# A change to a kernel

A Trainium2 kernel in Tile for eight cores. Each change is traced through the code before it is run; then its result is given, and at the end why.

## The reference

~~~python
import numpy as np
import jax
import jax.numpy as jnp
def _softmax(x, axis=-1):
    return jax.nn.softmax(x, axis=axis)
def _gelu(x):
    return jax.nn.gelu(x, approximate=True)
def _silu(x):
    return jax.nn.silu(x)
def _sigmoid(x):
    return jax.nn.sigmoid(x)
def _layernorm(x, axis=-1, eps=1e-05):
    m = jnp.mean(x, axis=axis, keepdims=True)
    v = jnp.var(x, axis=axis, keepdims=True)
    return (x - m) / jnp.sqrt(v + eps)
def _scatter_add(tgt, idx, src, axis=0):
    return tgt.at[idx].add(src)
def _segment_sum(src, seg, n):
    return jax.ops.segment_sum(src, seg, n)
kernel_name = 'mk_adaln_ffn_d1_seqx_r8_42eab4'
def setup_float32(seed: int=0):
    np.random.seed(seed)
    _w = jnp.asarray
    def _rec_inputs():
        import jax
        import jax.numpy as jnp
        _rk = jax.random.key(0)
        x = -0.000125 + 0.9999 * jax.random.normal(jax.random.fold_in(_rk, 1), (64, 32, 512), jnp.float32)
        _lenS = 32 - jax.random.randint(jax.random.fold_in(_rk, 7), (64,), 0, max(1, 32 // 4) + 1, jnp.int32)
        _lenS2 = 32 - jax.random.randint(jax.random.fold_in(_rk, 8), (64,), 0, max(1, 32 // 4) + 1, jnp.int32)
        cond_128 = 0.0061147 + 1.02565 * jax.random.normal(jax.random.fold_in(_rk, 11), (64, 128), jnp.float32)
        return (x, cond_128)
    x, cond_128 = _rec_inputs()
    def _L0_cond_setup():
        import jax, jax.numpy as jnp
        import numpy as np
        K = 8
        T = 1.0
        D_EMBD = 128
        IN_C = 32
        OUT_C = 32
        BS = 32
        H = 512
        HID = 128
        key = jax.random.key(0)
        ks = jax.random.split(key, 10)
        s = lambda fan_in: 1.0 / np.sqrt(fan_in)
        return {'x': jax.random.normal(ks[0], (BS, IN_C, H), dtype=jnp.float32), 'embedding': jax.random.normal(ks[1], (BS, D_EMBD), dtype=jnp.float32), 'W0': jax.random.normal(ks[2], (D_EMBD, HID), dtype=jnp.float32) * s(D_EMBD), 'b0': jnp.zeros((HID,), dtype=jnp.float32), 'W1': jax.random.normal(ks[3], (HID, HID), dtype=jnp.float32) * s(HID), 'b1': jnp.zeros((HID,), dtype=jnp.float32), 'W2': jax.random.normal(ks[4], (HID, K), dtype=jnp.float32) * s(HID), 'b2': jnp.zeros((K,), dtype=jnp.float32), 'weight': jax.random.normal(ks[5], (K, OUT_C, IN_C, 1), dtype=jnp.float32) * s(IN_C), 'bias_k': jax.random.normal(ks[6], (K, OUT_C), dtype=jnp.float32) * 0.1}
    _L0_cond_all = _L0_cond_setup()
    _L0_cond_in = {k: v for k, v in _L0_cond_all.items() if k in ('W0', 'b0', 'W1', 'b1', 'W2', 'b2', 'weight', 'bias_k')}
    del _L0_cond_all
    def _L0_ffn_setup():
        import jax, jax.numpy as jnp
        import numpy as np
        HID, INT, LAT, NE, K = (512, 1024, 256, 8, 2)
        LN_EPS = 1e-05
        def _layernorm(x, gamma, beta):
            mu = jnp.mean(x, axis=-1, keepdims=True)
            var = jnp.var(x, axis=-1, keepdims=True)
            return (x - mu) * jax.lax.rsqrt(var + LN_EPS) * gamma + beta
        key = jax.random.key(0)
        ks = jax.random.split(key, 8)
        s = lambda d: 1.0 / np.sqrt(d)
        return {'hidden_states': jax.random.normal(ks[0], (4, 256, HID), jnp.float32), 'gate_w': jax.random.normal(ks[1], (HID, NE), jnp.float32) * s(HID), 'up_w': jax.random.normal(ks[2], (HID, INT), jnp.float32) * s(HID), 'down_w': jax.random.normal(ks[3], (INT, HID), jnp.float32) * s(INT), 'fc1_w': jax.random.normal(ks[4], (HID, LAT), jnp.float32) * s(HID), 'fc2_w': jax.random.normal(ks[5], (LAT, HID), jnp.float32) * s(LAT), 'expert_w': jax.random.normal(ks[6], (LAT, LAT), jnp.float32), 'ln_gamma': jnp.ones((HID,), jnp.float32), 'ln_beta': jnp.zeros((HID,), jnp.float32)}
    _L0_ffn_all = _L0_ffn_setup()
    _L0_ffn_in = {k: v for k, v in _L0_ffn_all.items() if k in ('gate_w', 'up_w', 'down_w', 'fc1_w', 'fc2_w', 'expert_w', 'ln_gamma', 'ln_beta')}
    del _L0_ffn_all
    return {'x': x, 'cond_128': cond_128, 'L0_cond_W0': _L0_cond_in['W0'], 'L0_cond_b0': _L0_cond_in['b0'], 'L0_cond_W1': _L0_cond_in['W1'], 'L0_cond_b1': _L0_cond_in['b1'], 'L0_cond_W2': _L0_cond_in['W2'], 'L0_cond_b2': _L0_cond_in['b2'], 'L0_cond_weight': _L0_cond_in['weight'], 'L0_cond_bias_k': _L0_cond_in['bias_k'], 'L0_ffn_gate_w': _L0_ffn_in['gate_w'], 'L0_ffn_up_w': _L0_ffn_in['up_w'], 'L0_ffn_down_w': _L0_ffn_in['down_w'], 'L0_ffn_fc1_w': _L0_ffn_in['fc1_w'], 'L0_ffn_fc2_w': _L0_ffn_in['fc2_w'], 'L0_ffn_expert_w': _L0_ffn_in['expert_w'], 'L0_ffn_ln_gamma': _L0_ffn_in['ln_gamma'], 'L0_ffn_ln_beta': _L0_ffn_in['ln_beta']}
def reference_float32(x, cond_128, L0_cond_W0, L0_cond_b0, L0_cond_W1, L0_cond_b1, L0_cond_W2, L0_cond_b2, L0_cond_weight, L0_cond_bias_k, L0_ffn_gate_w, L0_ffn_up_w, L0_ffn_down_w, L0_ffn_fc1_w, L0_ffn_fc2_w, L0_ffn_expert_w, L0_ffn_ln_gamma, L0_ffn_ln_beta):
    import jax
    import jax.numpy as jnp
    def _L0_cond_ref(x, embedding, W0, b0, W1, b1, W2, b2, weight, bias_k):
        import jax, jax.numpy as jnp
        import numpy as np
        K = 8
        T = 1.0
        D_EMBD = 128
        IN_C = 32
        OUT_C = 32
        BS = 32
        H = 512
        HID = 128
        h = jax.nn.gelu(embedding @ W0 + b0, approximate=False)
        h = jax.nn.gelu(h @ W1 + b1, approximate=False)
        att = jax.nn.softmax((h @ W2 + b2) / T, axis=-1)
        agg_w = jnp.einsum('bk,koi->boi', att, weight[..., 0])
        agg_b = att @ bias_k
        out = jnp.einsum('boi,bih->boh', agg_w, x) + agg_b[:, :, None]
        return out
    def _L0_ffn_ref(hidden_states, gate_w, up_w, down_w, fc1_w, fc2_w, expert_w, ln_gamma, ln_beta):
        import jax, jax.numpy as jnp
        import numpy as np
        HID, INT, LAT, NE, K = (512, 1024, 256, 8, 2)
        LN_EPS = 1e-05
        def _layernorm(x, gamma, beta):
            mu = jnp.mean(x, axis=-1, keepdims=True)
            var = jnp.var(x, axis=-1, keepdims=True)
            return (x - mu) * jax.lax.rsqrt(var + LN_EPS) * gamma + beta
        logits = jnp.einsum('bsh,he->bse', hidden_states, gate_w)
        routing_weights, selected_experts = jax.lax.top_k(logits, K)
        h = jax.nn.relu(jnp.einsum('bsh,hi->bsi', hidden_states, up_w)) ** 2
        shared_out = jnp.einsum('bsi,ih->bsh', h, down_w)
        x_latent = jnp.einsum('bsh,hl->bsl', hidden_states, fc1_w)
        expert_out = jnp.einsum('bsl,lm->bsm', x_latent, expert_w)
        moe_out = expert_out * jnp.sum(routing_weights, axis=-1, keepdims=True)
        routed_out = jnp.einsum('bsl,lh->bsh', moe_out, fc2_w)
        return _layernorm(shared_out + routed_out, ln_gamma, ln_beta)
    x = x + _L0_ffn_ref(_L0_cond_ref(x, cond_128, L0_cond_W0, L0_cond_b0, L0_cond_W1, L0_cond_b1, L0_cond_W2, L0_cond_b2, L0_cond_weight, L0_cond_bias_k), L0_ffn_gate_w, L0_ffn_up_w, L0_ffn_down_w, L0_ffn_fc1_w, L0_ffn_fc2_w, L0_ffn_expert_w, L0_ffn_ln_gamma, L0_ffn_ln_beta)
    return x
_drawn_inputs = setup_float32
def setup_float32(seed=0):
    import zlib
    import numpy as np
    out = dict(_drawn_inputs(seed))
    spreads = {'L0_cond_b0': (0.0, 0.1),
     'L0_cond_b1': (0.0, 0.1),
     'L0_cond_b2': (0.0, 0.1),
     'L0_ffn_ln_gamma': (1.0, 0.2),
     'L0_ffn_ln_beta': (0.0, 0.1)}
    factors = {}
    for name, (base, spread) in spreads.items():
        noise = np.random.default_rng([zlib.crc32(name.encode()), seed]).standard_normal(out[name].shape)
        drawn = base * np.exp(spread * noise) if base else spread * noise
        out[name] = jnp.asarray(drawn.astype(out[name].dtype))
    for name, factor in factors.items():
        out[name] = (out[name] * factor).astype(out[name].dtype)
    return out
def setup_inputs():
    return {k: jnp.asarray(v).astype(jnp.bfloat16) for k, v in setup_float32(0).items()}
def reference(**inputs):
    out = reference_float32(**{k: v.astype(jnp.float32) for k, v in inputs.items()})
    return jax.tree.map(lambda v: v.astype(jnp.bfloat16), out)
~~~

## The kernel

This version passes the check below.

~~~python
import concourse.bass as bass
import concourse.tile as tile
from concourse import mybir
from concourse.libnrt import (
    PhysicalAddress,
    get_dma_mask_from_physical,
    logical_to_physical_core_id,
)
BF = mybir.dt.bfloat16
F32 = mybir.dt.float32
ALU = mybir.AluOpType
ACTF = mybir.ActivationFunctionType
AX = mybir.AxisListType
EPS = 1e-5
ARMS = 256
GROUPS = ((1, 2), (4, 5), (3, 6, 7))
def input_shard_spec() -> dict[str, tuple]:
    eight = ("core_a", "core_b", "hbm")
    return {"x": (eight, None, None), "cond_128": (eight, None)}
def _root(arm):
    lg = arm.logical - arm.logical % 8
    phys = logical_to_physical_core_id(lg, arm.node_id_4, trn_type="TRN2")
    mask = get_dma_mask_from_physical(int(arm) % 128, phys)
    return PhysicalAddress.from_phys(phys), mask
def _arriving(ranks):
    p0 = logical_to_physical_core_id(0, 0, trn_type="TRN2")
    masks = [get_dma_mask_from_physical(logical_to_physical_core_id(k, 0, trn_type="TRN2"), p0) for k in ranks]
    return sum(bin(m).count("1") for m in masks)
def kernel(tc: tile.TileContext, ins: dict, outs: list) -> None:
    nc = tc.nc
    with (
        tc.tile_pool(name="w", bufs=1) as wp,
        tc.tile_pool(name="s", bufs=1) as sp,
        tc.tile_pool(name="ps_a", bufs=2, space=bass.MemoryType.PSUM) as ps_a,
        tc.tile_pool(name="ps_u", bufs=4, space=bass.MemoryType.PSUM) as ps_u,
        tc.tile_pool(name="ps_z", bufs=2, space=bass.MemoryType.PSUM) as ps_z,
        nc.allow_non_contiguous_dma(reason="small transposed loads"),
        nc.allow_low_precision("bf16 operands of matmuls"),
        tc.manual_schedule(),
    ):
        _body(tc, nc, ins, outs[0], wp, sp, ps_a, ps_u, ps_z)
def _body(tc, nc, ins, out, wp, sp, ps_a, ps_u, ps_z):
    x, cond = ins["x"], ins["cond_128"]
    POOL, SP, ACT = mybir.EngineType.Pool, mybir.EngineType.SP, mybir.EngineType.Activation
    pe, act, dve, pool = nc.tensor, nc.scalar, nc.vector, nc.gpsimd
    recv = [wp.tile([128, 8, 512], BF, name=f"recv{t}") for t in range(2)]
    outsb = [wp.tile([128, 512], BF, name=f"outsb{t}") for t in range(2)]
    condT = sp.tile([128, 8], BF, name="condT")
    w0 = sp.tile([128, 128], BF, name="w0")
    w1 = sp.tile([128, 128], BF, name="w1")
    w2 = sp.tile([128, 8], BF, name="w2")
    b0 = sp.tile([128, 1], BF, name="b0")
    b1 = sp.tile([128, 1], BF, name="b1")
    b2 = sp.tile([1, 8], BF, name="b2")
    wk = sp.tile([128, 2, 32], BF, name="wk")
    bk = sp.tile([8, 32], BF, name="bk")
    gw = sp.tile([128, 4, 8], BF, name="gw")
    x_sb = wp.tile([128, 2, 512], BF, name="x_sb")
    fc1 = wp.tile([128, 4, 256], BF, name="fc1")
    ew = wp.tile([128, 2, 256], BF, name="ew")
    fc2 = wp.tile([128, 2, 512], BF, name="fc2")
    up = [wp.tile([128, 4, 512], BF, name=f"up{i}") for i in range(2)]
    dn = [wp.tile([128, 4, 512], BF, name=f"dn{i}") for i in range(2)]
    gam = wp.tile([128, 512], BF, name="gam")
    bet = wp.tile([128, 512], BF, name="bet")
    ident = sp.tile([128, 128], BF, name="ident")
    warm = sp.tile([128, 512], BF, name="warm")
    sel4 = sp.tile([128, 4], BF, name="sel4")
    selb = sp.tile([8, 8, 128], BF, name="selb")
    onerow = sp.tile([1, 128], BF, name="onerow")
    epst = sp.tile([128, 1], F32, name="epst")
    dum = sp.tile([128, 1], F32, name="dum")
    nc.sync.dma_start(out=condT[:], in_=cond[:, :].rearrange("b d -> d b"))
    act.dma_start(out=w0[:], in_=ins["L0_cond_W0"][:, :])
    pool.dma_start(out=b0[:], in_=ins["L0_cond_b0"][:].rearrange("(p o) -> p o", o=1))
    dve.memset(warm[:], 0.0)
    dve.memset(epst[:], EPS)
    dve.memset(ident[:], 1.0)
    dve.memset(sel4[:], 1.0)
    dve.memset(onerow[:], 1.0)
    dve.memset(selb[:], 1.0)
    nc.sync.dma_start(out=w1[:], in_=ins["L0_cond_W1"][:, :])
    act.dma_start(out=w2[:], in_=ins["L0_cond_W2"][:, :])
    pool.dma_start(out=b1[:], in_=ins["L0_cond_b1"][:].rearrange("(p o) -> p o", o=1))
    act.dma_start(out=wk[:], in_=ins["L0_cond_weight"][:, :, :, :].rearrange("(c k) o i u -> (k o) c (i u)", c=2))
    nc.sync.dma_start(out=x_sb[:], in_=x[:, :, :].rearrange("(g b) i h -> (b i) g h", g=2))
    act.activation(out=dum[:], in_=epst[:], func=ACTF.Gelu)
    pool.dma_start(out=b2[:], in_=ins["L0_cond_b2"][:].rearrange("(o k) -> o k", o=1))
    pool.affine_select(out=ident[:], in_=ident[:], pattern=[[-1, 128]], compare_op=ALU.is_equal,
                       fill=0.0, base=0, channel_multiplier=1)
    pool.affine_select(out=sel4[:], in_=sel4[:], pattern=[[-32, 4]], compare_op=ALU.is_equal,
                       fill=0.0, base=0, channel_multiplier=1)
    pool.affine_select(out=selb[:], in_=selb[:], pattern=[[-1, 8], [0, 128]], compare_op=ALU.is_equal,
                       fill=0.0, base=0, channel_multiplier=1)
    pool.dma_start(out=bk[:], in_=ins["L0_cond_bias_k"][:, :])
    pool.dma_start(out=gw[:], in_=ins["L0_ffn_gate_w"][:, :].rearrange("(j p) e -> p j e", p=128))
    pool.dma_start(out=gam[:], in_=ins["L0_ffn_ln_gamma"][:].partition_broadcast(128))
    pool.dma_start(out=bet[:], in_=ins["L0_ffn_ln_beta"][:].partition_broadcast(128))
    nc.sync.dma_start(out=ew[:], in_=ins["L0_ffn_expert_w"][:, :].rearrange("(j p) m -> p j m", p=128))
    nc.sync.dma_start(out=fc2[:], in_=ins["L0_ffn_fc2_w"][:, :].rearrange("(j p) m -> p j m", p=128))
    upv = ins["L0_ffn_up_w"][:, :].rearrange("(j p) m -> p j m", p=128)
    for i in range(2):
        nc.sync.dma_start(out=up[i][:], in_=upv[:, :, i * 512:(i + 1) * 512])
    nc.sync.dma_start(out=fc1[:], in_=ins["L0_ffn_fc1_w"][:, :].rearrange("(j p) m -> p j m", p=128))
    dnv = ins["L0_ffn_down_w"][:, :].rearrange("(i j p) m -> i p j m", p=128, i=2)
    for i in range(2):
        nc.sync.dma_start(out=dn[i][:], in_=dnv[i])
    wz = ps_z.tile([128, 512], F32, name="z")
    def dummy(n, count=1):
        for _ in range(count):
            pe.matmul(wz[:, :n], lhsT=warm[:, :128], rhs=warm[:, :n], start=True, stop=True)
    dummy(256, 9)
    h1p = ps_a.tile([128, 8], F32, name="a")
    pe.matmul(h1p[:], lhsT=w0[:], rhs=condT[:], start=True, stop=True)
    h1 = sp.tile([128, 8], BF, name="h1")
    act.activation(out=h1[:], in_=h1p[:], func=ACTF.Gelu, bias=b0[:, 0:1])
    dummy(128, 4)
    h2p = ps_a.tile([128, 8], F32, name="a")
    pe.matmul(h2p[:], lhsT=w1[:], rhs=h1[:], start=True, stop=True)
    h2 = sp.tile([128, 8, 32], BF, name="h2")
    act.activation(out=h2[:], in_=h2p[:].unsqueeze(2).to_broadcast([128, 8, 32]), func=ACTF.Gelu, bias=b1[:, 0:1])
    act.activation(out=dum[:], in_=epst[:], func=ACTF.Exp)
    wkr = sp.tile([128, 2, 4, 32], BF, name="wkr")
    dve.tensor_copy(out=wkr[:], in_=wk[:].unsqueeze(2).to_broadcast([128, 2, 4, 32]))
    wtp = ps_u.tile([128, 8, 32], F32, name="u")
    for c in range(2):
        pe.matmul(wtp[:, 4 * c:4 * c + 4, :].rearrange("p k o -> p (k o)"),
                  lhsT=wkr[:, c].rearrange("p b i -> p (b i)"), rhs=ident[:],
                  start=True, stop=True, skip_group_check=True)
    wt = sp.tile([128, 32, 8], BF, name="wt")
    dve.tensor_copy(out=wt[:].rearrange("p o k -> p k o"), in_=wtp[:])
    dummy(128, 2)
    lg = ps_a.tile([128, 2, 8], F32, name="a")
    for g in range(2):
        pe.matmul(lg[:, g, :], lhsT=h2[:, 4 * g:4 * g + 4, :].rearrange("p b i -> p (b i)"), rhs=w2[:],
                  start=True, stop=False, skip_group_check=True)
        pe.matmul(lg[:, g, :], lhsT=onerow[:], rhs=b2[:], start=False, stop=True, skip_group_check=True)
    mx = sp.tile([128, 2], F32, name="mx")
    dve.tensor_reduce(out=mx[:], in_=lg[:], axis=AX.X, op=ALU.max, negate=True)
    es = sp.tile([128, 2, 8], F32, name="es")
    sm = sp.tile([128, 2], F32, name="smx")
    for g in range(2):
        act.activation(out=es[:, g, :], in_=lg[:, g, :], func=ACTF.Exp, bias=mx[:, g:g + 1], accum_out=sm[:, g:g + 1])
    et = sp.tile([128, 2, 256], BF, name="et")
    etp = ps_u.tile([128, 2, 256], F32, name="u")
    for mj in range(2):
        for lj in range(2):
            pe.matmul(etp[:, mj, lj * 128:(lj + 1) * 128], lhsT=ew[:, lj, mj * 128:(mj + 1) * 128],
                      rhs=ident[:], start=True, stop=True, skip_group_check=True)
    act.copy(out=et[:], in_=etp[:])
    rs = sp.tile([128, 2], F32, name="rs")
    dve.reciprocal(out=rs[:], in_=sm[:])
    att = sp.tile([128, 2, 8], BF, name="att")
    dve.tensor_tensor(out=att[:], in0=es[:], in1=rs[:].unsqueeze(2).to_broadcast([128, 2, 8]), op=ALU.mult)
    atp = ps_a.tile([8, 8], F32, name="a")
    for g in range(2):
        pe.matmul(atp[:, 4 * g:4 * g + 4], lhsT=att[:, g, :], rhs=sel4[:], start=True, stop=True, skip_group_check=True)
    attT = sp.tile([8, 8], BF, name="attT")
    act.copy(out=attT[:], in_=atp[:])
    ag = sp.tile([128, 2, 32], BF, name="ag")
    for g in range(2):
        pr = sp.tile([128, 32, 8], BF, name=f"pr{g}")
        dve.tensor_tensor(out=pr[:], in0=wt[:], in1=att[:, g, :].unsqueeze(1).to_broadcast([128, 32, 8]), op=ALU.mult)
        dve.tensor_reduce(out=ag[:, g, :], in_=pr[:], axis=AX.X, op=ALU.add)
    bip = ps_a.tile([8, 32], F32, name="a")
    pe.matmul(bip[:], lhsT=attT[:], rhs=bk[:], start=True, stop=True)
    bi = sp.tile([8, 32], BF, name="bi")
    act.copy(out=bi[:], in_=bip[:])
    mm = wp.tile([128, 2, 512], BF, name="mm")
    for lj in range(2):
        mp = ps_u.tile([128, 512], F32, name="u")
        for mj in range(2):
            pe.matmul(mp[:], lhsT=et[:, mj, lj * 128:(lj + 1) * 128], rhs=fc2[:, mj, :], start=mj == 0, stop=mj == 1)
        if lj == 0:
            bbp = ps_a.tile([128, 256], F32, name="a")
            for b in range(8):
                pe.matmul(bbp[:, b * 32:(b + 1) * 32], lhsT=selb[:, b, :], rhs=bi[:], start=True, stop=True,
                          skip_group_check=True)
            bb = sp.tile([128, 2, 4, 32], F32, name="bb")
            act.copy(out=bb[:].rearrange("p g b o -> p (g b o)"), in_=bbp[:])
        act.copy(out=mm[:, lj, :], in_=mp[:])
    act.activation(out=dum[:], in_=epst[:], func=ACTF.Sqrt)
    xcT = wp.tile([128, 4, 2, 4, 32], BF, name="xcT")
    xps = [ps_u.tile([128, 4, 2, 32], F32, name="u") for _ in range(4)]
    for g in range(2):
        for j in range(4):
            for b in range(4):
                pe.matmul(xps[b][:, j, g, :], lhsT=x_sb[32 * b:32 * b + 32, g, j * 128:(j + 1) * 128],
                          rhs=ag[32 * b:32 * b + 32, g, :], start=True, stop=True, skip_group_check=True)
    for b in range(4):
        dve.tensor_tensor(out=xcT[:, :, :, b, :], in0=xps[b][:],
                          in1=bb[:, :, b, :].unsqueeze(1).to_broadcast([128, 4, 2, 32]), op=ALU.add)
    xcT = xcT[:].rearrange("p j g b o -> p j (g b o)")
    gp = ps_a.tile([128, 2, 8], F32, name="a")
    for t in range(2):
        for j in range(4):
            pe.matmul(gp[:, t, :], lhsT=xcT[:, j, t * 128:(t + 1) * 128], rhs=gw[:, j, :],
                      start=j == 0, stop=j == 3, skip_group_check=True)
    gs = sp.tile([128, 2, 8], F32, name="gs")
    act.copy(out=gs[:], in_=gp[:])
    top = sp.tile([128, 2, 8], F32, name="top")
    rw = sp.tile([128, 2], F32, name="rw")
    rwr = sp.tile([128, 2, 128], BF, name="rwr")
    for t in range(2):
        dve.max(out=top[:, t, :], in_=gs[:, t, :])
    dve.tensor_tensor(out=rw[:], in0=top[:, :, 0], in1=top[:, :, 1], op=ALU.add)
    dve.tensor_copy(out=rwr[:], in_=rw[:].unsqueeze(2).to_broadcast([128, 2, 128]))
    r2 = wp.tile([128, 8, 256], BF, name="r2")
    rb = sp.tile([128, 256], F32, name="rb")
    for cc in range(4):
        u = ps_u.tile([128, 2, 256], F32, name="u")
        for c2 in range(2):
            c = cc * 2 + c2
            for j in range(4):
                pe.matmul(u[:, c2, :], lhsT=up[c // 4][:, j, (c % 4) * 128:(c % 4 + 1) * 128],
                          rhs=xcT[:, j, :], start=j == 0, stop=j == 3, skip_group_check=True)
        r1 = sp.tile([128, 2, 256], BF, name=f"r1_{cc}")
        act.activation(out=r1[:], in_=u[:], func=ACTF.Relu)
        dve.tensor_tensor(out=r2[:, 2 * cc:2 * cc + 2, :], in0=r1[:], in1=r1[:], op=ALU.mult)
        if cc == 1:
            rbp = ps_a.tile([128, 256], F32, name="a")
            for t in range(2):
                pe.matmul(rbp[:, t * 128:(t + 1) * 128], lhsT=rwr[:, t, :], rhs=ident[:], start=True, stop=True,
                          skip_group_check=True)
            act.copy(out=rb[:], in_=rbp[:])
    xl = wp.tile([128, 2, 256], BF, name="xl")
    xlp = ps_u.tile([128, 2, 256], F32, name="u")
    for l in range(2):
        for j in range(4):
            pe.matmul(xlp[:, l, :], lhsT=fc1[:, j, l * 128:(l + 1) * 128], rhs=xcT[:, j, :],
                      start=j == 0, stop=j == 3, skip_group_check=True)
    dve.tensor_tensor(out=xl[:], in0=xlp[:], in1=rb[:].unsqueeze(1).to_broadcast([128, 2, 256]), op=ALU.mult)
    xb = wp.tile([128, 2, 512], F32, name="xb")
    pool.tensor_tensor(out=xb[:], in0=x_sb[:], in1=bet[:].unsqueeze(1).to_broadcast([128, 2, 512]), op=ALU.add)
    ov = out[:, :, :].rearrange("b i h -> (b i) h").rearrange("(r t p) h -> t p r h", t=2, p=128)
    with tc.collective(replica_groups=[list(range(8))], shared_outs=[recv[0][:], recv[1][:]],
                       sems=2 * len(GROUPS)) as cc_:
        for t in range(2):
            z = ps_z.tile([128, 512], F32, name="z")
            for c in range(8):
                pe.matmul(z[:], lhsT=r2[:, c, t * 128:(t + 1) * 128], rhs=dn[c // 4][:, c % 4, :],
                          start=c == 0, stop=False)
            for l in range(2):
                pe.matmul(z[:], lhsT=xl[:, l, t * 128:(t + 1) * 128], rhs=mm[:, l, :], start=False, stop=l == 1)
            st = sp.tile([128, 6], F32, name=f"st{t}")
            dve.bn_stats(out=st[:], in_=z[:])
            mv = sp.tile([128, 2], F32, name=f"mv{t}")
            dve.bn_aggr(out=mv[:], in_=st[:])
            sd = sp.tile([128, 1], F32, name=f"sd{t}")
            act.activation(out=sd[:], in_=mv[:, 1:2], func=ACTF.Sqrt, bias=epst[:])
            tt = wp.tile([128, 512], F32, name=f"tt{t}")
            dve.scalar_tensor_tensor(out=tt[:], in0=z[:], scalar=mv[:, 0:1], in1=gam[:], op0=ALU.subtract, op1=ALU.mult)
            rstd = sp.tile([128, 1], F32, name=f"rstd{t}")
            dve.reciprocal(out=rstd[:], in_=sd[:])
            dve.scalar_tensor_tensor(out=outsb[t][:], in0=tt[:], scalar=rstd[:], in1=xb[:, t, :], op0=ALU.mult, op1=ALU.add)
            for arm in tc.SwitchCoreId([POOL, SP], n=ARMS):
                r = arm.logical % 8
                if r == 0:
                    nc.sync.dma_start(out=ov[t, :, 0, :], in_=outsb[t][:])
                    if t == 0:
                        cc_.wait_entry_barrier(synchronizes=[recv[0][:], recv[1][:]])
                    for q, ranks in enumerate(GROUPS):
                        cc_.wait_inc(cc_.sems[t * len(GROUPS) + q], _arriving(ranks),
                                     acquire=[recv[t][:, k, :] for k in ranks])
                        lo = ranks[0]
                        if ranks[-1] - lo == len(ranks) - 1:
                            nc.sync.dma_start(out=ov[t, :, lo:ranks[-1] + 1, :], in_=recv[t][:, lo:ranks[-1] + 1, :])
                        else:
                            nc.sync.dma_start(out=ov[t, :, 3, :], in_=recv[t][:, 3, :])
                            nc.sync.dma_start(out=ov[t, :, 6:8, :], in_=recv[t][:, 6:8, :])
                else:
                    q = [r in ranks for ranks in GROUPS].index(True)
                    pa, m = _root(arm)
                    cc_.remote_dma(recv[t][:, r, :], outsb[t][:], remote_sem=cc_.sems[t * len(GROUPS) + q],
                                   pid=pa.pnc, routing_id=pa.rid, dma_engine_mask=m)
~~~

## The check

Each version is built for the chip and then run in the instruction-level simulator with its race detector on. The run must end, and the outputs must be finite and agree with the reference within bounds. A version can fail by a data race, a semaphore race, a deadlock, NaN or inf, wrong values, a read of memory that it has not written, or a refusal by the build. The simulator fills memory that was never written with NaN and refuses most reads of bytes that still belong to an earlier tile. Tile gives a tile its slot at its first write; tiles of one tag take their slots in the order in which the code first writes them, while other ready work may be reordered; a deadlock over slots is found when the kernel is built.

## Change 1, to the kernel above

~~~diff
--- before.py
+++ after.py
@@ -41,8 +41,8 @@
         _body(tc, nc, ins, outs[0], wp, sp, ps_a, ps_u, ps_z)
 def _body(tc, nc, ins, out, wp, sp, ps_a, ps_u, ps_z):
     x, cond = ins["x"], ins["cond_128"]
-    POOL, SP, ACT = mybir.EngineType.Pool, mybir.EngineType.SP, mybir.EngineType.Activation
-    pe, act, dve, pool = nc.tensor, nc.scalar, nc.vector, nc.gpsimd
+    POOL, SP = mybir.EngineType.Pool, mybir.EngineType.SP
+    pe, act, dve, pool, sync = nc.tensor, nc.scalar, nc.vector, nc.gpsimd, nc.sync
     recv = [wp.tile([128, 8, 512], BF, name=f"recv{t}") for t in range(2)]
     outsb = [wp.tile([128, 512], BF, name=f"outsb{t}") for t in range(2)]
     condT = sp.tile([128, 8], BF, name="condT")
@@ -64,138 +64,152 @@
     gam = wp.tile([128, 512], BF, name="gam")
     bet = wp.tile([128, 512], BF, name="bet")
     ident = sp.tile([128, 128], BF, name="ident")
-    warm = sp.tile([128, 512], BF, name="warm")
-    sel4 = sp.tile([128, 4], BF, name="sel4")
-    selb = sp.tile([8, 8, 128], BF, name="selb")
-    onerow = sp.tile([1, 128], BF, name="onerow")
+    warm = sp.tile([128, 256], BF, name="warm")
+    ones = sp.tile([128, 128], BF, name="ones")
     epst = sp.tile([128, 1], F32, name="epst")
-    dum = sp.tile([128, 1], F32, name="dum")
-    nc.sync.dma_start(out=condT[:], in_=cond[:, :].rearrange("b d -> d b"))
+    sync.dma_start(out=condT[:], in_=cond[:, :].rearrange("b d -> d b"))
     act.dma_start(out=w0[:], in_=ins["L0_cond_W0"][:, :])
     pool.dma_start(out=b0[:], in_=ins["L0_cond_b0"][:].rearrange("(p o) -> p o", o=1))
+    act.preload_act_table_set("gelu_and_others")
     dve.memset(warm[:], 0.0)
+    dve.memset(ident[:], 1.0)
+    dve.memset(ones[:], 1.0)
     dve.memset(epst[:], EPS)
-    dve.memset(ident[:], 1.0)
-    dve.memset(sel4[:], 1.0)
-    dve.memset(onerow[:], 1.0)
-    dve.memset(selb[:], 1.0)
-    nc.sync.dma_start(out=w1[:], in_=ins["L0_cond_W1"][:, :])
+    act.dma_start(out=w1[:], in_=ins["L0_cond_W1"][:, :])
+    pool.dma_start(out=b1[:], in_=ins["L0_cond_b1"][:].rearrange("(p o) -> p o", o=1))
+    sync.dma_start(out=x_sb[:], in_=x[:, :, :].rearrange("(g b) i h -> (b i) g h", g=2))
     act.dma_start(out=w2[:], in_=ins["L0_cond_W2"][:, :])
-    pool.dma_start(out=b1[:], in_=ins["L0_cond_b1"][:].rearrange("(p o) -> p o", o=1))
+    pool.dma_start(out=b2[:], in_=ins["L0_cond_b2"][:].rearrange("(o k) -> o k", o=1))
     act.dma_start(out=wk[:], in_=ins["L0_cond_weight"][:, :, :, :].rearrange("(c k) o i u -> (k o) c (i u)", c=2))
-    nc.sync.dma_start(out=x_sb[:], in_=x[:, :, :].rearrange("(g b) i h -> (b i) g h", g=2))
-    act.activation(out=dum[:], in_=epst[:], func=ACTF.Gelu)
-    pool.dma_start(out=b2[:], in_=ins["L0_cond_b2"][:].rearrange("(o k) -> o k", o=1))
+    pool.dma_start(out=bk[:], in_=ins["L0_cond_bias_k"][:, :])
     pool.affine_select(out=ident[:], in_=ident[:], pattern=[[-1, 128]], compare_op=ALU.is_equal,
                        fill=0.0, base=0, channel_multiplier=1)
-    pool.affine_select(out=sel4[:], in_=sel4[:], pattern=[[-32, 4]], compare_op=ALU.is_equal,
-                       fill=0.0, base=0, channel_multiplier=1)
-    pool.affine_select(out=selb[:], in_=selb[:], pattern=[[-1, 8], [0, 128]], compare_op=ALU.is_equal,
-                       fill=0.0, base=0, channel_multiplier=1)
-    pool.dma_start(out=bk[:], in_=ins["L0_cond_bias_k"][:, :])
     pool.dma_start(out=gw[:], in_=ins["L0_ffn_gate_w"][:, :].rearrange("(j p) e -> p j e", p=128))
+    sync.dma_start(out=ew[:], in_=ins["L0_ffn_expert_w"][:, :].rearrange("(j p) m -> p j m", p=128))
+    sync.dma_start(out=fc2[:], in_=ins["L0_ffn_fc2_w"][:, :].rearrange("(j p) m -> p j m", p=128))
+    pool.dma_start(out=bet[:], in_=ins["L0_ffn_ln_beta"][:].partition_broadcast(128))
     pool.dma_start(out=gam[:], in_=ins["L0_ffn_ln_gamma"][:].partition_broadcast(128))
-    pool.dma_start(out=bet[:], in_=ins["L0_ffn_ln_beta"][:].partition_broadcast(128))
-    nc.sync.dma_start(out=ew[:], in_=ins["L0_ffn_expert_w"][:, :].rearrange("(j p) m -> p j m", p=128))
-    nc.sync.dma_start(out=fc2[:], in_=ins["L0_ffn_fc2_w"][:, :].rearrange("(j p) m -> p j m", p=128))
     upv = ins["L0_ffn_up_w"][:, :].rearrange("(j p) m -> p j m", p=128)
     for i in range(2):
-        nc.sync.dma_start(out=up[i][:], in_=upv[:, :, i * 512:(i + 1) * 512])
-    nc.sync.dma_start(out=fc1[:], in_=ins["L0_ffn_fc1_w"][:, :].rearrange("(j p) m -> p j m", p=128))
+        sync.dma_start(out=up[i][:], in_=upv[:, :, i * 512:(i + 1) * 512])
     dnv = ins["L0_ffn_down_w"][:, :].rearrange("(i j p) m -> i p j m", p=128, i=2)
+    sync.dma_start(out=fc1[:], in_=ins["L0_ffn_fc1_w"][:, :].rearrange("(j p) m -> p j m", p=128))
     for i in range(2):
-        nc.sync.dma_start(out=dn[i][:], in_=dnv[i])
+        sync.dma_start(out=dn[i][:], in_=dnv[i])
     wz = ps_z.tile([128, 512], F32, name="z")
     def dummy(n, count=1):
         for _ in range(count):
             pe.matmul(wz[:, :n], lhsT=warm[:, :128], rhs=warm[:, :n], start=True, stop=True)
-    dummy(256, 9)
+    dummy(256, 8)
     h1p = ps_a.tile([128, 8], F32, name="a")
     pe.matmul(h1p[:], lhsT=w0[:], rhs=condT[:], start=True, stop=True)
     h1 = sp.tile([128, 8], BF, name="h1")
     act.activation(out=h1[:], in_=h1p[:], func=ACTF.Gelu, bias=b0[:, 0:1])
-    dummy(128, 4)
+    dummy(256, 2)
     h2p = ps_a.tile([128, 8], F32, name="a")
     pe.matmul(h2p[:], lhsT=w1[:], rhs=h1[:], start=True, stop=True)
+    h2s = sp.tile([128, 8], BF, name="h2s")
+    act.activation(out=h2s[:], in_=h2p[:], func=ACTF.Gelu, bias=b1[:, 0:1])
+    act.preload_act_table_set("natural_log_exp_and_others")
+    wkr = sp.tile([128, 2, 4, 32], BF, name="wkr")
     h2 = sp.tile([128, 8, 32], BF, name="h2")
-    act.activation(out=h2[:], in_=h2p[:].unsqueeze(2).to_broadcast([128, 8, 32]), func=ACTF.Gelu, bias=b1[:, 0:1])
-    act.activation(out=dum[:], in_=epst[:], func=ACTF.Exp)
-    wkr = sp.tile([128, 2, 4, 32], BF, name="wkr")
+    dve.tensor_copy(out=h2[:], in_=h2s[:].unsqueeze(2).to_broadcast([128, 8, 32]))
     dve.tensor_copy(out=wkr[:], in_=wk[:].unsqueeze(2).to_broadcast([128, 2, 4, 32]))
+    dummy(256, 2)
+    lg = ps_a.tile([128, 2, 8], F32, name="a")
+    for g in range(2):
+        pe.matmul(lg[:, g, :], lhsT=ones[0:1, :], rhs=b2[:], start=True, stop=False, skip_group_check=True)
+        pe.matmul(lg[:, g, :], lhsT=h2[:, 4 * g:4 * g + 4, :].rearrange("p b i -> p (b i)"), rhs=w2[:],
+                  start=False, stop=True, skip_group_check=True)
     wtp = ps_u.tile([128, 8, 32], F32, name="u")
     for c in range(2):
         pe.matmul(wtp[:, 4 * c:4 * c + 4, :].rearrange("p k o -> p (k o)"),
                   lhsT=wkr[:, c].rearrange("p b i -> p (b i)"), rhs=ident[:],
                   start=True, stop=True, skip_group_check=True)
-    wt = sp.tile([128, 32, 8], BF, name="wt")
-    dve.tensor_copy(out=wt[:].rearrange("p o k -> p k o"), in_=wtp[:])
-    dummy(128, 2)
-    lg = ps_a.tile([128, 2, 8], F32, name="a")
-    for g in range(2):
-        pe.matmul(lg[:, g, :], lhsT=h2[:, 4 * g:4 * g + 4, :].rearrange("p b i -> p (b i)"), rhs=w2[:],
-                  start=True, stop=False, skip_group_check=True)
-        pe.matmul(lg[:, g, :], lhsT=onerow[:], rhs=b2[:], start=False, stop=True, skip_group_check=True)
-    mx = sp.tile([128, 2], F32, name="mx")
-    dve.tensor_reduce(out=mx[:], in_=lg[:], axis=AX.X, op=ALU.max, negate=True)
-    es = sp.tile([128, 2, 8], F32, name="es")
-    sm = sp.tile([128, 2], F32, name="smx")
-    for g in range(2):
-        act.activation(out=es[:, g, :], in_=lg[:, g, :], func=ACTF.Exp, bias=mx[:, g:g + 1], accum_out=sm[:, g:g + 1])
-    et = sp.tile([128, 2, 256], BF, name="et")
     etp = ps_u.tile([128, 2, 256], F32, name="u")
     for mj in range(2):
         for lj in range(2):
             pe.matmul(etp[:, mj, lj * 128:(lj + 1) * 128], lhsT=ew[:, lj, mj * 128:(mj + 1) * 128],
                       rhs=ident[:], start=True, stop=True, skip_group_check=True)
+    mx = sp.tile([128, 2], F32, name="mx")
+    dve.tensor_reduce(out=mx[:], in_=lg[:], axis=AX.X, op=ALU.max)
+    ls = sp.tile([128, 2, 8], F32, name="ls")
+    dve.tensor_tensor(out=ls[:], in0=lg[:], in1=mx[:].unsqueeze(2).to_broadcast([128, 2, 8]), op=ALU.subtract)
+    es = sp.tile([128, 2, 8], BF, name="es")
+    act.activation(out=es[:], in_=ls[:], func=ACTF.Exp)
+    wt = sp.tile([128, 32, 8], BF, name="wt")
+    dve.tensor_copy(out=wt[:].rearrange("p o k -> p k o"), in_=wtp[:])
+    et = sp.tile([128, 2, 256], BF, name="et")
     act.copy(out=et[:], in_=etp[:])
+    pr = sp.tile([128, 2, 32, 8], BF, name="pr")
+    sm = sp.tile([128, 2], F32, name="smx")
     rs = sp.tile([128, 2], F32, name="rs")
+    red = sp.tile([128, 2, 32], F32, name="red")
+    ag = sp.tile([128, 2, 32], BF, name="ag")
+    dve.tensor_tensor(out=pr[:, 0], in0=wt[:], in1=es[:, 0, :].unsqueeze(1).to_broadcast([128, 32, 8]), op=ALU.mult)
+    dve.tensor_reduce(out=sm[:], in_=es[:], axis=AX.X, op=ALU.add)
+    dve.tensor_reduce(out=red[:, 0], in_=pr[:, 0], axis=AX.X, op=ALU.add)
     dve.reciprocal(out=rs[:], in_=sm[:])
-    att = sp.tile([128, 2, 8], BF, name="att")
-    dve.tensor_tensor(out=att[:], in0=es[:], in1=rs[:].unsqueeze(2).to_broadcast([128, 2, 8]), op=ALU.mult)
-    atp = ps_a.tile([8, 8], F32, name="a")
-    for g in range(2):
-        pe.matmul(atp[:, 4 * g:4 * g + 4], lhsT=att[:, g, :], rhs=sel4[:], start=True, stop=True, skip_group_check=True)
-    attT = sp.tile([8, 8], BF, name="attT")
-    act.copy(out=attT[:], in_=atp[:])
-    ag = sp.tile([128, 2, 32], BF, name="ag")
-    for g in range(2):
-        pr = sp.tile([128, 32, 8], BF, name=f"pr{g}")
-        dve.tensor_tensor(out=pr[:], in0=wt[:], in1=att[:, g, :].unsqueeze(1).to_broadcast([128, 32, 8]), op=ALU.mult)
-        dve.tensor_reduce(out=ag[:, g, :], in_=pr[:], axis=AX.X, op=ALU.add)
-    bip = ps_a.tile([8, 32], F32, name="a")
-    pe.matmul(bip[:], lhsT=attT[:], rhs=bk[:], start=True, stop=True)
-    bi = sp.tile([8, 32], BF, name="bi")
-    act.copy(out=bi[:], in_=bip[:])
+    dve.tensor_tensor(out=pr[:, 1], in0=wt[:], in1=es[:, 1, :].unsqueeze(1).to_broadcast([128, 32, 8]), op=ALU.mult)
+    dve.tensor_scalar(out=ag[:, 0], in0=red[:, 0], scalar1=rs[:, 0:1], scalar2=None, op0=ALU.mult)
+    dve.tensor_reduce(out=red[:, 1], in_=pr[:, 1], axis=AX.X, op=ALU.add)
+    dve.tensor_scalar(out=ag[:, 1], in0=red[:, 1], scalar1=rs[:, 1:2], scalar2=None, op0=ALU.mult)
+    esp = ps_a.tile([8, 256], F32, name="a")
+    for g in range(2):
+        pe.matmul(esp[:, g * 128:(g + 1) * 128], lhsT=es[:, g, :], rhs=ident[:], start=True, stop=True,
+                  skip_group_check=True)
+    esT = sp.tile([8, 256], BF, name="esT")
+    act.copy(out=esT[:], in_=esp[:])
+    mps = [ps_z.tile([128, 512], F32, name="z") for _ in range(2)]
+    for mj in range(2):
+        pe.matmul(mps[0][:], lhsT=et[:, mj, 0:128], rhs=fc2[:, mj, :], start=mj == 0, stop=mj == 1)
+    abp = ps_a.tile([128, 2, 32], F32, name="a")
+    for g in range(2):
+        pe.matmul(abp[:, g, :], lhsT=esT[:, g * 128:(g + 1) * 128], rhs=bk[:], start=True, stop=True,
+                  skip_group_check=True)
+    agb = sp.tile([128, 2, 32], BF, name="agb")
+    for g in range(2):
+        act.activation(out=agb[:, g, :], in_=abp[:, g, :], func=ACTF.Copy, scale=rs[:, g:g + 1])
+    xcT = wp.tile([128, 4, 2, 4, 32], BF, name="xcT")
+    xps = [ps_u.tile([128, 2, 4, 32], F32, name="u") for _ in range(4)]
+    for g in range(2):
+        for j in range(4):
+            for b in range(4):
+                pe.matmul(xps[b][:, g, j, :], lhsT=x_sb[32 * b:32 * b + 32, g, j * 128:(j + 1) * 128],
+                          rhs=ag[32 * b:32 * b + 32, g, :], start=True, stop=False, skip_group_check=True)
+        for j in range(4):
+            for b in range(4):
+                pe.matmul(xps[b][:, g, j, :], lhsT=ones[32 * b:32 * b + 1, :], rhs=agb[32 * b:32 * b + 1, g, :],
+                          start=False, stop=True, skip_group_check=True)
+        for b in range(4):
+            if b < 2:
+                act.copy(out=xcT[:, :, g, b, :], in_=xps[b][:, g])
+            else:
+                dve.tensor_copy(out=xcT[:, :, g, b, :], in_=xps[b][:, g])
+        if g == 0:
+            for mj in range(2):
+                pe.matmul(mps[1][:], lhsT=et[:, mj, 128:256], rhs=fc2[:, mj, :], start=mj == 0, stop=mj == 1)
     mm = wp.tile([128, 2, 512], BF, name="mm")
     for lj in range(2):
-        mp = ps_u.tile([128, 512], F32, name="u")
-        for mj in range(2):
-            pe.matmul(mp[:], lhsT=et[:, mj, lj * 128:(lj + 1) * 128], rhs=fc2[:, mj, :], start=mj == 0, stop=mj == 1)
-        if lj == 0:
-            bbp = ps_a.tile([128, 256], F32, name="a")
-            for b in range(8):
-                pe.matmul(bbp[:, b * 32:(b + 1) * 32], lhsT=selb[:, b, :], rhs=bi[:], start=True, stop=True,
-                          skip_group_check=True)
-            bb = sp.tile([128, 2, 4, 32], F32, name="bb")
-            act.copy(out=bb[:].rearrange("p g b o -> p (g b o)"), in_=bbp[:])
-        act.copy(out=mm[:, lj, :], in_=mp[:])
-    act.activation(out=dum[:], in_=epst[:], func=ACTF.Sqrt)
-    xcT = wp.tile([128, 4, 2, 4, 32], BF, name="xcT")
-    xps = [ps_u.tile([128, 4, 2, 32], F32, name="u") for _ in range(4)]
-    for g in range(2):
-        for j in range(4):
-            for b in range(4):
-                pe.matmul(xps[b][:, j, g, :], lhsT=x_sb[32 * b:32 * b + 32, g, j * 128:(j + 1) * 128],
-                          rhs=ag[32 * b:32 * b + 32, g, :], start=True, stop=True, skip_group_check=True)
-    for b in range(4):
-        dve.tensor_tensor(out=xcT[:, :, :, b, :], in0=xps[b][:],
-                          in1=bb[:, :, b, :].unsqueeze(1).to_broadcast([128, 4, 2, 32]), op=ALU.add)
-    xcT = xcT[:].rearrange("p j g b o -> p j (g b o)")
+        act.copy(out=mm[:, lj, :], in_=mps[lj][:])
+    xc2 = xcT[:].rearrange("p j g b o -> p j (g b o)")
+    def xc(j, t):
+        return xc2[:, j, t * 128:(t + 1) * 128]
+    r2 = wp.tile([128, 2, 8, 128], BF, name="r2")
+    def up_half(t, h):
+        u = ps_u.tile([128, 4, 128], F32, name="u")
+        for c in range(4):
+            for j in range(4):
+                pe.matmul(u[:, c, :], lhsT=up[h][:, j, c * 128:(c + 1) * 128], rhs=xc(j, t),
+                          start=j == 0, stop=j == 3, skip_group_check=True)
+        r1 = sp.tile([128, 4, 128], BF, name=f"r1_{t}{h}")
+        act.activation(out=r1[:], in_=u[:], func=ACTF.Relu)
+        dve.tensor_tensor(out=r2[:, t, 4 * h:4 * h + 4, :], in0=r1[:], in1=r1[:], op=ALU.mult)
+    up_half(0, 0)
     gp = ps_a.tile([128, 2, 8], F32, name="a")
     for t in range(2):
         for j in range(4):
-            pe.matmul(gp[:, t, :], lhsT=xcT[:, j, t * 128:(t + 1) * 128], rhs=gw[:, j, :],
-                      start=j == 0, stop=j == 3, skip_group_check=True)
+            pe.matmul(gp[:, t, :], lhsT=xc(j, t), rhs=gw[:, j, :], start=j == 0, stop=j == 3, skip_group_check=True)
     gs = sp.tile([128, 2, 8], F32, name="gs")
     act.copy(out=gs[:], in_=gp[:])
     top = sp.tile([128, 2, 8], F32, name="top")
@@ -205,31 +219,21 @@
         dve.max(out=top[:, t, :], in_=gs[:, t, :])
     dve.tensor_tensor(out=rw[:], in0=top[:, :, 0], in1=top[:, :, 1], op=ALU.add)
     dve.tensor_copy(out=rwr[:], in_=rw[:].unsqueeze(2).to_broadcast([128, 2, 128]))
-    r2 = wp.tile([128, 8, 256], BF, name="r2")
+    up_half(0, 1)
+    rbp = ps_a.tile([128, 256], F32, name="a")
+    for t in range(2):
+        pe.matmul(rbp[:, t * 128:(t + 1) * 128], lhsT=rwr[:, t, :], rhs=ident[:], start=True, stop=True,
+                  skip_group_check=True)
     rb = sp.tile([128, 256], F32, name="rb")
-    for cc in range(4):
-        u = ps_u.tile([128, 2, 256], F32, name="u")
-        for c2 in range(2):
-            c = cc * 2 + c2
-            for j in range(4):
-                pe.matmul(u[:, c2, :], lhsT=up[c // 4][:, j, (c % 4) * 128:(c % 4 + 1) * 128],
-                          rhs=xcT[:, j, :], start=j == 0, stop=j == 3, skip_group_check=True)
-        r1 = sp.tile([128, 2, 256], BF, name=f"r1_{cc}")
-        act.activation(out=r1[:], in_=u[:], func=ACTF.Relu)
-        dve.tensor_tensor(out=r2[:, 2 * cc:2 * cc + 2, :], in0=r1[:], in1=r1[:], op=ALU.mult)
-        if cc == 1:
-            rbp = ps_a.tile([128, 256], F32, name="a")
-            for t in range(2):
-                pe.matmul(rbp[:, t * 128:(t + 1) * 128], lhsT=rwr[:, t, :], rhs=ident[:], start=True, stop=True,
-                          skip_group_check=True)
-            act.copy(out=rb[:], in_=rbp[:])
+    act.copy(out=rb[:], in_=rbp[:])
     xl = wp.tile([128, 2, 256], BF, name="xl")
     xlp = ps_u.tile([128, 2, 256], F32, name="u")
     for l in range(2):
         for j in range(4):
-            pe.matmul(xlp[:, l, :], lhsT=fc1[:, j, l * 128:(l + 1) * 128], rhs=xcT[:, j, :],
+            pe.matmul(xlp[:, l, :], lhsT=fc1[:, j, l * 128:(l + 1) * 128], rhs=xc2[:, j, :],
                       start=j == 0, stop=j == 3, skip_group_check=True)
     dve.tensor_tensor(out=xl[:], in0=xlp[:], in1=rb[:].unsqueeze(1).to_broadcast([128, 2, 256]), op=ALU.mult)
+    up_half(1, 0)
     xb = wp.tile([128, 2, 512], F32, name="xb")
     pool.tensor_tensor(out=xb[:], in0=x_sb[:], in1=bet[:].unsqueeze(1).to_broadcast([128, 2, 512]), op=ALU.add)
     ov = out[:, :, :].rearrange("b i h -> (b i) h").rearrange("(r t p) h -> t p r h", t=2, p=128)
@@ -237,26 +241,28 @@
                        sems=2 * len(GROUPS)) as cc_:
         for t in range(2):
             z = ps_z.tile([128, 512], F32, name="z")
-            for c in range(8):
-                pe.matmul(z[:], lhsT=r2[:, c, t * 128:(t + 1) * 128], rhs=dn[c // 4][:, c % 4, :],
-                          start=c == 0, stop=False)
-            for l in range(2):
-                pe.matmul(z[:], lhsT=xl[:, l, t * 128:(t + 1) * 128], rhs=mm[:, l, :], start=False, stop=l == 1)
+            lin = [(xl[:, l, t * 128:(t + 1) * 128], mm[:, l, :]) for l in range(2)]
+            ffn = [(r2[:, t, c, :], dn[c // 4][:, c % 4, :]) for c in range(8)]
+            parts = lin + ffn
+            for i, (a, b) in enumerate(parts):
+                pe.matmul(z[:], lhsT=a, rhs=b, start=i == 0, stop=i == 9)
+            if t == 0:
+                up_half(1, 1)
             st = sp.tile([128, 6], F32, name=f"st{t}")
             dve.bn_stats(out=st[:], in_=z[:])
             mv = sp.tile([128, 2], F32, name=f"mv{t}")
             dve.bn_aggr(out=mv[:], in_=st[:])
-            sd = sp.tile([128, 1], F32, name=f"sd{t}")
-            act.activation(out=sd[:], in_=mv[:, 1:2], func=ACTF.Sqrt, bias=epst[:])
+            lv = sp.tile([128, 1], F32, name=f"lv{t}")
+            act.activation(out=lv[:], in_=mv[:, 1:2], func=ACTF.Ln, bias=epst[:])
+            rstd = sp.tile([128, 1], F32, name=f"rstd{t}")
+            act.activation(out=rstd[:], in_=lv[:], func=ACTF.Exp, scale=-0.5)
             tt = wp.tile([128, 512], F32, name=f"tt{t}")
             dve.scalar_tensor_tensor(out=tt[:], in0=z[:], scalar=mv[:, 0:1], in1=gam[:], op0=ALU.subtract, op1=ALU.mult)
-            rstd = sp.tile([128, 1], F32, name=f"rstd{t}")
-            dve.reciprocal(out=rstd[:], in_=sd[:])
             dve.scalar_tensor_tensor(out=outsb[t][:], in0=tt[:], scalar=rstd[:], in1=xb[:, t, :], op0=ALU.mult, op1=ALU.add)
             for arm in tc.SwitchCoreId([POOL, SP], n=ARMS):
                 r = arm.logical % 8
                 if r == 0:
-                    nc.sync.dma_start(out=ov[t, :, 0, :], in_=outsb[t][:])
+                    sync.dma_start(out=ov[t, :, 0, :], in_=outsb[t][:])
                     if t == 0:
                         cc_.wait_entry_barrier(synchronizes=[recv[0][:], recv[1][:]])
                     for q, ranks in enumerate(GROUPS):
@@ -264,10 +270,10 @@
                                      acquire=[recv[t][:, k, :] for k in ranks])
                         lo = ranks[0]
                         if ranks[-1] - lo == len(ranks) - 1:
-                            nc.sync.dma_start(out=ov[t, :, lo:ranks[-1] + 1, :], in_=recv[t][:, lo:ranks[-1] + 1, :])
+                            sync.dma_start(out=ov[t, :, lo:ranks[-1] + 1, :], in_=recv[t][:, lo:ranks[-1] + 1, :])
                         else:
-                            nc.sync.dma_start(out=ov[t, :, 3, :], in_=recv[t][:, 3, :])
-                            nc.sync.dma_start(out=ov[t, :, 6:8, :], in_=recv[t][:, 6:8, :])
+                            sync.dma_start(out=ov[t, :, 3, :], in_=recv[t][:, 3, :])
+                            sync.dma_start(out=ov[t, :, 6:8, :], in_=recv[t][:, 6:8, :])
                 else:
                     q = [r in ranks for ranks in GROUPS].index(True)
                     pa, m = _root(arm)
~~~

### Trace

1. Hunks in order.
 - Aliases: `ACT` goes, `sync` is added.
 - Constants: `warm` shrinks to [128, 256]; `sel4`, `selb`, `onerow` and `dum` go; `ones` [128, 128] is new. The DMA order changes, and `preload_act_table_set` replaces the dummy activations.
 - Conditioning: `h2s` is new and DVE broadcasts it to `h2`. `lg` starts with the `b2` matmul. The softmax stays unnormalised in `es`, and `rs` scales `red` into `ag`.
 - Bias: `esp`, `esT`, `abp`, `agb` replace `atp`, `bip`, `bbp`.
 - Mixing: `xps[b]` becomes [128, 2, 4, 32] under tag "u", with a second matmul pass that adds the bias. `mps` moves to tag "z".
 - FFN: `up_half(t, h)` fills `r2` [128, 2, 8, 128].
 - Tail: `z` takes `lin` before `ffn`; `rstd` comes from Ln and Exp.

2. Constants. `warm` has 256 columns and the widest dummy is `dummy(256, ...)`, so it is covered. `ones` is memset whole before any matmul reads `ones[0:1, :]` or `ones[32 * b:32 * b + 1, :]`. `ident` is memset and then passed through `affine_select` as before. `epst` is still read as a bias, and its memset remains. Every removed name is gone from the later lines too.

3. Do the shapes of the conditioning close? `h2s` [128, 8] is broadcast to `h2` [128, 8, 32] and sliced 4 × 32 = 128 columns as lhsT, giving `lg[:, g, :]` [128, 8]. The `b2` term is lhsT `ones[0:1, :]` [1, 128] by rhs [1, 8]. For g=0: start=True, then start=False on the same 8 columns. For g=1: start=True clears the bank's bits, but g=0 is already complete and its data stays. Each pair is adjacent, so `lg` is right.

4. Softmax: `mx` is no longer negated, and the subtraction uses it with the matching sign. One operand, `lg`, is in PSUM and the other is in SBUF, which suits VectorE. `sm` sums `es`; `rs` is written before either `tensor_scalar` reads it. `pr[:, 0]`, `red[:, 0]`, `pr[:, 1]` and `red[:, 1]` are each written before use, with `red` in F32.

5. Bias rows: `esp[:, g*128:...]` = es[:, g, :].T by identity, [8, 128], two blocks of 512 bytes in one bank. `abp[:, g, :]` = esT block [8, 128] by `bk` [8, 32], giving [128, 32], with row 32b belonging to batch 4g+b. `rs[:, g:g+1]` scales it into `agb`. Row 32b of `agb` holds the bias that batch needs.

6. Slots. Tag "z" has 2: `wz` takes one, `mps[0]` the other. `mps[1]` is first written after all dummies, so `wz` can be released; its writer waits only for earlier PE work. Then `z` for t=0 needs the copy of `mps[0]`, which precedes it. Tag "u" has 4: `wtp` and `etp`, then `xps[0..3]`. The last two wait for the copies into `wt` and `et`, both earlier in the code. The `up_half` tiles wait for the `xps` copies, also earlier. Tag "a" runs through `h1p`, `h2p`, `lg`, `esp`, `abp`, `gp`, `rbp`, each consumed before the second successor. No cycle appears.

7. Now the mixing loop. For g=0 the first pass runs
 `pe.matmul(xps[b][:, g, j, :], ..., start=True, stop=False, skip_group_check=True)` over j=0..3, with b inside. The second pass then runs the same outputs with `start=False, stop=True`. One `xps[b]` is 2·4·32·4 = 1024 bytes, so all of g and j lie in one 2 KiB bank. The output spans 128 partitions, hence all four quadrants. Does j=0's written bit survive until its bias matmul?

8. Run xps[0], g=0.
 - j=0, start=True: clears the bank's bits, writes columns 0–31, sets their bits.
 - j=1, start=True: clears the bank again, including 0–31, and sets 32–63.
 - j=2: only 64–95 set.
 - j=3: only 96–127 set.
 The PSUM page of the Trainium skill says that `first_mm` clears the bits of the whole bank in the written quadrants, and that a later matmul without it overwrites where a bit is clear.
 - Bias j=0: bits of 0–31 are clear, so the product is replaced by the bias alone and the bits are set.
 - Bias j=1 and j=2: the same replacement.
 - Bias j=3: bits set, so the bias is added as meant.
 The mixed product of `x_sb` and `ag` is lost for j=0, 1, 2.

9. Could the order within PE rescue it? The TensorE page states that matmuls start and complete in program order. For b=1, 2, 3 the row groups differ, but each b has its own tile, hence its own bank, and within one b all matmuls use one row group. The clears in the first pass therefore precede the bias matmuls. Nothing sits between the passes to restore bits. `skip_group_check=True` also removes the check that might have refused this.

10. g=1 repeats the pattern at columns 128–255: its j=0..2 blocks end as bias alone, and j=3 is right. The g=0 copies into `xcT[:, :, g, b, :]` read the same bank that g=1 writes; same-bank accesses of two engines within one tile are serialised, so that gives no race. All bytes read have been written, so no NaN source exists here.

11. Size of the damage: `xcT` for j=0..2 carries 384 of 512 features as a constant per (batch, output channel), in place of the mixture over x. `bias_k` has spread 0.1, while the lost product is of order the attention-averaged weights by unit x. Gate, up and fc1 all contract over these j. Layernorm rescales the result to unit spread, so a wrong direction is an error of order one in `out`, far outside a bf16 bound.

12. Remaining places. `up_half`: each `u[:, c, :]` finishes its four j before the next c starts, so the bank clear is harmless there. `gp` and `xlp` do likewise. `r2[:, t, c, :]` for h=1 fills 4..7; `up_half(1, 1)` is issued after z for t=0 and before z for t=1. `parts` has 10 entries, start at 0 and stop at 9. `mm`, `xl` and `rb` are written earlier.

13. Tail: exp(-0.5·ln(var+eps)) is 1/sqrt, and Ln and Exp share the preloaded set by the ScalarE page. `Relu` and copies are filler functions in every set. The semaphore lines are untouched apart from the alias. Whether the builder takes both preload names is not printed; this leaves a small chance of refusal.

14. Weighing: one certain fault, on every schedule, is the loss of three quarters of `xcT` through repeated bank clears between a group's first and second matmul. It is silent and finite. No race, cycle or unwritten read was found. The forecast is that the run ends with finite outputs that disagree with the reference.

Verdict before the run: it gives wrong values (chance of passing: 4 in 100).

### Result

The version gave wrong values.

~~~text
AssertionError: relative error 7.174495e-01 > 2e-2
assert 0.7174494846317346 < 0.02
~~~

## Trying a fix

Step 8 found this fault: the message's relative error, 7.174495e-01 against 2e-2, is finite and wrong, as step 11 expects. A repair can put each bias matmul before the bank's next `start=True`; pairing it with its product does so and keeps every flag.

~~~diff
--- before.py
+++ after.py
@@ -178,6 +178,4 @@
                 pe.matmul(xps[b][:, g, j, :], lhsT=x_sb[32 * b:32 * b + 32, g, j * 128:(j + 1) * 128],
                           rhs=ag[32 * b:32 * b + 32, g, :], start=True, stop=False, skip_group_check=True)
-        for j in range(4):
-            for b in range(4):
                 pe.matmul(xps[b][:, g, j, :], lhsT=ones[32 * b:32 * b + 1, :], rhs=agb[32 * b:32 * b + 1, g, :],
                           start=False, stop=True, skip_group_check=True)
~~~

Each 32-column block of `xps[b]` now gets its product and its bias with no other write to that bank between them. A later clear meets only finished blocks and leaves their data. Tiles, slots and matmul count are unchanged, and both matmuls of a pair use row group b. The remaining risk is a second value error hidden by the first, such as rounding of the unnormalised `es`; the shapes and the tail give no sign of one. Chance of passing: 92 in 100.

The patched version passed the check.

The run confirms that pairing each product with its bias brings the output within bounds; the patched version was not run on a chip. It cures the fault. It gives up the separate bias pass: every product after the first in PE order now stands behind a bias matmul that needs `agb`. By the rule for the bits, flags could have been mended instead, with one `start=True` per bank, at g=0 and j=0, which keeps both passes.

## Why change 1 failed

The deciding rule is on the PSUM page of the Trainium skill: a `first_mm` matmul clears the written-bits of the whole 2 KiB bank in the quadrants it writes, and a later matmul without it overwrites where the bit is clear. The first kernel also repeated `start=True` here, but with `stop=True` and no second matmul; VectorE added the bias from `bb`.

A chip would be harmed too: the page reports this as measured on trn2, wrong numbers with no error. The failing version on a chip: not run.

The trace in hindsight. The forecast before the first run was right. Steps 7 and 8 decided it: the 1024-byte tile in one bank, then the bits run block by block. Step 9 ruled out a rescue by matmul order. Recounted: 384 of 512, slots of tags "z", "u" and "a", ten entries in `parts`, 512-byte blocks of `esp`. The doubt in step 13 about the two preload names is settled: the failing version, which uses both, built and ran to a comparison. Step 9's remark that the skipped check "might have refused this" is a guess that no run shows. Step 6 is inexact on one tile: after `xps` tag "u" has five more tiles, so the fifth, from `up_half(1, 1)`, follows the `u` tile of `up_half(0, 0)` and waits for its Relu, which is also earlier in the code. No second fault was named, and the patched version passed with none showing.

To carry over. When a bias or second term is moved into PSUM as a later pass over several blocks of one bank, list every `start=True` issued in that bank between a block's first matmul and its last; any one on other columns that writes the same quadrants makes the block's next matmul overwrite.
